# Moving part of the transposes in the attention and norm phases from PE to a DRAM regroup plus DVE block transposes, with matching host layouts and a reworked start-up

A Trainium2 kernel in Tile, reviewed for correctness before it was run.

## The reference

~~~python
import numpy as np
import jax
import jax.numpy as jnp
def _softmax(x, axis=-1):
    return jax.nn.softmax(x, axis=axis)
def _gelu(x):
    return jax.nn.gelu(x, approximate=True)
def _silu(x):
    return jax.nn.silu(x)
def _sigmoid(x):
    return jax.nn.sigmoid(x)
def _layernorm(x, axis=-1, eps=1e-05):
    m = jnp.mean(x, axis=axis, keepdims=True)
    v = jnp.var(x, axis=axis, keepdims=True)
    return (x - m) / jnp.sqrt(v + eps)
def _scatter_add(tgt, idx, src, axis=0):
    return tgt.at[idx].add(src)
def _segment_sum(src, seg, n):
    return jax.ops.segment_sum(src, seg, n)
kernel_name = 'mk_flamingo_gated_d1_seqx_r4_cdcfcd'
def setup_inputs(seed: int=0):
    np.random.seed(seed)
    _w = jnp.asarray
    def _rec_inputs():
        import jax
        import jax.numpy as jnp
        _rk = jax.random.key(seed)
        x = 7.22e-05 + 1 * jax.random.normal(jax.random.fold_in(_rk, 1), (4, 512, 512), jnp.float32)
        _lenS = 512 - jax.random.randint(jax.random.fold_in(_rk, 7), (4,), 0, max(1, 512 // 4) + 1, jnp.int32)
        _lenS2 = 512 - jax.random.randint(jax.random.fold_in(_rk, 8), (4,), 0, max(1, 512 // 4) + 1, jnp.int32)
        _ctx_1024P = jax.random.normal(jax.random.fold_in(_rk, 11), (4, 16, 256), jnp.float32)
        _ctx_1024c = jax.random.dirichlet(jax.random.fold_in(_rk, 511), 0.3 * jnp.ones((16,), jnp.float32), (4, 512))
        _ctx_1024t = jnp.einsum('bsk,bkd->bsd', _ctx_1024c, _ctx_1024P)
        _ctx_1024t = _ctx_1024t * jax.lax.rsqrt(jnp.mean(jnp.square(_ctx_1024t)) + 1e-12) * 0.953939
        ctx_1024 = 2.81802e-05 + 1.00001 * (_ctx_1024t + 0.3 * jax.random.normal(jax.random.fold_in(_rk, 611), (4, 512, 256), jnp.float32))
        _g = jax.random.normal(jax.random.fold_in(_rk, 9001), (2, 1), jnp.float32)
        _g = jnp.sign(_g) * jnp.maximum(jnp.abs(_g), 1.0) + (_g == 0) * 1.0
        g_xattn = _g[0]
        g_ffn = _g[1]
        return (x, ctx_1024, g_xattn, g_ffn)
    x, ctx_1024, g_xattn, g_ffn = _rec_inputs()
    def _L0_xattn_setup():
        import jax, jax.numpy as jnp
        import numpy as np
        key = jax.random.key(seed)
        ks = jax.random.split(key, 6)
        B, L, N, C, D = (8, 128, 512, 256, 128)
        return {'teacher_logits': jax.random.normal(ks[0], (B, L, N), dtype=jnp.float32), 'teacher_features': jax.random.normal(ks[1], (B, N, C), dtype=jnp.float32), 'Wq': jax.random.normal(ks[2], (D, C), dtype=jnp.float32) * (1.0 / np.sqrt(C)), 'bq': jnp.zeros((D,), dtype=jnp.float32), 'Wk': jax.random.normal(ks[3], (D, C), dtype=jnp.float32) * (1.0 / np.sqrt(C)), 'bk': jnp.zeros((D,), dtype=jnp.float32)}
    _L0_xattn_all = _L0_xattn_setup()
    _L0_xattn_in = {k: v for k, v in _L0_xattn_all.items() if k in ('Wq', 'bq', 'Wk', 'bk')}
    del _L0_xattn_all
    def _L0_ffn_setup():
        import jax, jax.numpy as jnp
        import numpy as np
        D = 512
        H = 352
        E = 8
        TOP_K = 2
        B, S = (4, 512)
        def _swiglu(x, Wg, Wu, Wd):
            return jax.nn.silu(x @ Wg) * (x @ Wu) @ Wd
        key = jax.random.key(seed)
        ks = jax.random.split(key, 10)
        sc = 0.02
        x = jax.random.normal(ks[0], (B, S, D), dtype=jnp.float32)
        Wg_s = jax.random.normal(ks[1], (D, H), dtype=jnp.float32) * sc
        Wu_s = jax.random.normal(ks[2], (D, H), dtype=jnp.float32) * sc
        Wd_s = jax.random.normal(ks[3], (H, D), dtype=jnp.float32) * sc
        Wg = jax.random.normal(ks[4], (E, D, H), dtype=jnp.float32) * sc
        Wu = jax.random.normal(ks[5], (E, D, H), dtype=jnp.float32) * sc
        Wd = jax.random.normal(ks[6], (E, H, D), dtype=jnp.float32) * sc
        Wr = jax.random.normal(ks[7], (D, E), dtype=jnp.float32) * sc
        br = jax.random.normal(ks[8], (E,), dtype=jnp.float32) * sc
        rb = jnp.zeros((E,), dtype=jnp.float32)
        return {'x': x, 'Wg_s': Wg_s, 'Wu_s': Wu_s, 'Wd_s': Wd_s, 'Wg': Wg, 'Wu': Wu, 'Wd': Wd, 'Wr': Wr, 'br': br, 'rb': rb}
    _L0_ffn_all = _L0_ffn_setup()
    _L0_ffn_in = {k: v for k, v in _L0_ffn_all.items() if k in ('Wg_s', 'Wu_s', 'Wd_s', 'Wg', 'Wu', 'Wd', 'Wr', 'br', 'rb')}
    del _L0_ffn_all
    return {'x': x, 'ctx_1024': ctx_1024, 'g_xattn': g_xattn, 'g_ffn': g_ffn, 'L0_xattn_Wq': _L0_xattn_in['Wq'], 'L0_xattn_bq': _L0_xattn_in['bq'], 'L0_xattn_Wk': _L0_xattn_in['Wk'], 'L0_xattn_bk': _L0_xattn_in['bk'], 'L0_ffn_Wg_s': _L0_ffn_in['Wg_s'], 'L0_ffn_Wu_s': _L0_ffn_in['Wu_s'], 'L0_ffn_Wd_s': _L0_ffn_in['Wd_s'], 'L0_ffn_Wg': _L0_ffn_in['Wg'], 'L0_ffn_Wu': _L0_ffn_in['Wu'], 'L0_ffn_Wd': _L0_ffn_in['Wd'], 'L0_ffn_Wr': _L0_ffn_in['Wr'], 'L0_ffn_br': _L0_ffn_in['br'], 'L0_ffn_rb': _L0_ffn_in['rb']}
def reference(x, ctx_1024, g_xattn, g_ffn, L0_xattn_Wq, L0_xattn_bq, L0_xattn_Wk, L0_xattn_bk, L0_ffn_Wg_s, L0_ffn_Wu_s, L0_ffn_Wd_s, L0_ffn_Wg, L0_ffn_Wu, L0_ffn_Wd, L0_ffn_Wr, L0_ffn_br, L0_ffn_rb):
    import jax
    import jax.numpy as jnp
    def _L0_xattn_ref(teacher_logits, teacher_features, Wq, bq, Wk, bk):
        import jax, jax.numpy as jnp
        import numpy as np
        query = jnp.einsum('bnc,dc->bnd', teacher_features, Wq) + bq
        key = jnp.einsum('bnc,dc->bnd', teacher_features, Wk) + bk
        energy = jnp.einsum('bnd,bmd->bnm', query, key)
        attention = jax.nn.softmax(energy, axis=-1)
        x_m = jnp.einsum('bln,bmn->blm', teacher_logits, attention)
        return x_m
    def _L0_ffn_ref(x, Wg_s, Wu_s, Wd_s, Wg, Wu, Wd, Wr, br, rb):
        import jax, jax.numpy as jnp
        import numpy as np
        D = 512
        H = 352
        E = 8
        TOP_K = 2
        B, S = (4, 512)
        def _swiglu(x, Wg, Wu, Wd):
            return jax.nn.silu(x @ Wg) * (x @ Wu) @ Wd
        shared_out = _swiglu(x, Wg_s, Wu_s, Wd_s)
        logits = x @ Wr + br + rb
        probs = jax.nn.sigmoid(logits)
        top_v, top_i = jax.lax.top_k(probs, TOP_K)
        top_v = top_v / jnp.sum(top_v, axis=-1, keepdims=True)
        w = jnp.sum(top_v[..., None] * jax.nn.one_hot(top_i, E, dtype=x.dtype), axis=-2)
        routed_out = jnp.zeros_like(x)
        for e in range(E):
            routed_out = routed_out + _swiglu(x, Wg[e], Wu[e], Wd[e]) * w[..., e:e + 1]
        return shared_out + routed_out
    x = x + jnp.tanh(g_xattn[0]) * _L0_xattn_ref(_layernorm(x, axis=-1), ctx_1024, L0_xattn_Wq, L0_xattn_bq, L0_xattn_Wk, L0_xattn_bk)
    x = x + jnp.tanh(g_ffn[0]) * _L0_ffn_ref(_layernorm(x, axis=-1), L0_ffn_Wg_s, L0_ffn_Wu_s, L0_ffn_Wd_s, L0_ffn_Wg, L0_ffn_Wu, L0_ffn_Wd, L0_ffn_Wr, L0_ffn_br, L0_ffn_rb)
    return x
_drawn_inputs = setup_inputs
def setup_inputs(seed=0):
    import zlib
    import numpy as np
    out = dict(_drawn_inputs(seed))
    spreads = {'L0_xattn_bq': (0.0, 0.1), 'L0_xattn_bk': (0.0, 0.1), 'L0_ffn_rb': (0.0, 0.1)}
    factors = {}
    for name, (base, spread) in spreads.items():
        noise = np.random.default_rng([zlib.crc32(name.encode()), seed]).standard_normal(out[name].shape)
        drawn = base * np.exp(spread * noise) if base else spread * noise
        out[name] = jnp.asarray(drawn.astype(out[name].dtype))
    for name, factor in factors.items():
        out[name] = (out[name] * factor).astype(out[name].dtype)
    return out
~~~

## The kernel before

This version passed the check below.

~~~python
from contextlib import ExitStack
import concourse.bass as bass
import concourse.tile as tile
from concourse import mybir
from concourse.bass import ts
from concourse.masks import make_identity, make_upper_triangular
from concourse._compat import with_exitstack
F32 = mybir.dt.float32
I32 = mybir.dt.int32
AF = mybir.ActivationFunctionType
ALU = mybir.AluOpType
AX = mybir.AxisListType
PSUM = bass.MemoryType.PSUM
DRAM = bass.MemoryType.DRAM
P = 128
LN_EPS = 1e-5
@with_exitstack
def flamingo_block(
    ctx: ExitStack,
    tc: tile.TileContext,
    x: bass.AP,
    xT: bass.AP,
    ctxT: bass.AP,
    g_xattn: bass.AP,
    g_ffn: bass.AP,
    wqT: bass.AP,
    bq: bass.AP,
    wkT: bass.AP,
    bk: bass.AP,
    wg_s: bass.AP,
    wu_s: bass.AP,
    wd_s: bass.AP,
    wg: bass.AP,
    wu: bass.AP,
    wd: bass.AP,
    wr: bass.AP,
    br: bass.AP,
    rb: bass.AP,
    out: bass.AP,
):
    nc = tc.nc
    B, S, D = x.shape
    _, C, N = ctxT.shape
    DA = wqT.shape[1]
    E, _, H = wg.shape
    T = B * S
    TOP_K = 2
    assert N == D and N <= 512 and S <= 512 and DA == P
    NS, ND, NCC, NN = S // P, D // P, C // P, N // P
    FT = [(f, min(P, H - f)) for f in range(0, H, P)]
    NF = len(FT)
    HF = H // P
    Q = 32
    NQ = P // Q
    HP = wd.shape[1]
    HQ = HP // NQ
    assert HP == NF * P
    JB = T // P
    assert E * JB == P
    NBLK = (TOP_K * T + E * (P - 1)) // P
    GU = ND * 2 * H
    EW = GU + NF * D
    const = ctx.enter_context(tc.tile_pool(name="const", bufs=1))
    small = ctx.enter_context(tc.tile_pool(name="small", bufs=2))
    dram = ctx.enter_context(tc.tile_pool(name="dram", bufs=1, space=DRAM))
    ps_mm = ctx.enter_context(tc.tile_pool(name="ps_mm", bufs=4, space=PSUM))
    ps_tr = ctx.enter_context(tc.tile_pool(name="ps_tr", bufs=2, space=PSUM))
    ps_out = ctx.enter_context(tc.tile_pool(name="ps_out", bufs=2, space=PSUM))
    xz_d = dram.tile([(T // P + 1) * NQ * P, D // NQ], F32, name="xz_d")
    slot_d = dram.tile([E * T, 2], F32, name="slot_d")
    wbig = const.tile([P, E * EW], F32, tag="wbig", name="wbig")
    x_all = const.tile([P, B * NS * D], F32, tag="x_all", name="x_all")
    h_all = const.tile([P, 2 * NS * H], F32, tag="h_all", name="h_all")
    class Space:
        def __init__(self, t, at):
            self.t, self.at = t, at
        def take(self, *shape):
            n = 1
            for k in shape:
                n *= k
            v = self.t[:, self.at : self.at + n]
            self.at += n
            if len(shape) == 2:
                v = v.rearrange("p (a b) -> p a b", b=shape[1])
            return v
    early = 3
    sp = Space(wbig, early * EW)
    ctx_v = [sp.take(NCC, N) for _ in range(2)]
    qT_v = [sp.take(N) for _ in range(2)]
    kT_v = [sp.take(N) for _ in range(2)]
    ex_v = [sp.take(N) for _ in range(3)]
    xT_v = [sp.take(ND, S) for _ in range(2)]
    attT_v = [sp.take(NN, N) for _ in range(2)]
    xnT_v = [sp.take(ND, S) for _ in range(2)]
    xn_v = [sp.take(D) for _ in range(4)]
    h_v = [sp.take(H) for _ in range(NS)]
    assert sp.at <= E * EW
    x_sb = [
        x_all[:, b * NS * D : (b + 1) * NS * D].rearrange("p (s d) -> p s d", d=D)
        for b in range(B)
    ]
    h_sb = [h_all[:, i * H : (i + 1) * H] for i in range(2 * NS)]
    h_sb[NS:NS] = h_v
    sp = Space(x_all, 0)
    zx_v = [sp.take(NQ, D // NQ) for _ in range(4)]
    xgT_v = [sp.take(ND, P) for _ in range(2)]
    sgr_v = h_sb[2 * NS : 2 * NS + 2]
    hr_v = [sp.take(HP) for _ in range(2)]
    zhr_v = [sp.take(NQ, HQ) for _ in range(3)]
    hTr_v = [sp.take(NF, P) for _ in range(2)]
    assert sp.at <= (B - 1) * NS * D
    def col(ap, name):
        t = const.tile([P, 1], F32, tag=name, name=name)
        nc.scalar.dma_start(out=t, in_=ap.rearrange("(d o) -> d o", o=1))
        return t
    def row(ap, n, name):
        t = const.tile([P, n], F32, tag=name, name=name)
        nc.gpsimd.dma_start(
            out=t, in_=ap.rearrange("(o n) -> o n", o=1).broadcast_to([P, n])
        )
        return t
    sp = Space(const.tile([P, 2 * NF * P], F32, tag="wqk", name="wqk"), 0)
    wq_sb, wk_sb = sp.take(NCC, DA), sp.take(NCC, DA)
    sp.at = 0
    hT_s = [sp.take(NF, P) for _ in range(2)]
    def load_context(b):
        for c in range(NCC):
            nc.sync.dma_start(out=ctx_v[b % 2][:, c, :], in_=ctxT[b, ts(c, P), :])
    def load_rows(b):
        nc.sync.dma_start(out=x_sb[b], in_=x[b].rearrange("(s p) d -> p s d", p=P))
    def load_transposed(b):
        nc.sync.dma_start(out=xT_v[b % 2], in_=xT[b].rearrange("(c p) s -> p c s", p=P))
    nc.sync.dma_start(out=wq_sb, in_=wqT.rearrange("(c p) d -> p c d", p=P))
    load_context(0)
    nc.sync.dma_start(out=wk_sb, in_=wkT.rearrange("(c p) d -> p c d", p=P))
    bq_sb = col(bq, "bq_sb")
    bk_sb = col(bk, "bk_sb")
    load_context(1)
    load_transposed(0)
    load_rows(0)
    gx_sb = row(g_xattn, 1, "gx_sb")
    gf_sb = row(g_ffn, 1, "gf_sb")
    br_sb = row(br, E, "br_sb")
    rb_sb = row(rb, E, "rb_sb")
    HR = H + E
    ws = const.tile([P, ND, H + HR], F32, tag="ws", name="ws")
    wsd = const.tile([P, NF, D], F32, tag="wsd", name="wsd")
    sp = Space(ws.rearrange("p c f -> p (c f)"), H + HR)
    y_v = [sp.take(D) for _ in range(3)]
    tab4 = sp.take(NQ, P)
    assert sp.at <= ND * (H + HR)
    def load_down(dst, src):
        nc.sync.dma_start(
            out=dst[:, :HF, :], in_=src[: HF * P, :].rearrange("(c p) d -> p c d", p=P)
        )
        if HF < NF:
            nc.sync.dma_start(out=dst[: H - HF * P, HF, :], in_=src[HF * P :, :])
    def load_shared():
        for lo, src in ((0, wg_s), (H, wu_s), (2 * H, wr)):
            nc.sync.dma_start(
                out=ws[:, :, lo : lo + src.shape[1]],
                in_=src.rearrange("(c p) f -> p c f", p=P),
            )
        load_down(wsd, wd_s)
    def load_expert(e):
        gu = wbig[:, e * EW : e * EW + GU].rearrange("p (c f) -> p c f", f=2 * H)
        nc.sync.dma_start(out=gu[:, :, :H], in_=wg[e].rearrange("(c p) f -> p c f", p=P))
        nc.sync.dma_start(out=gu[:, :, H:], in_=wu[e].rearrange("(c p) f -> p c f", p=P))
        nc.sync.dma_start(
            out=wbig[:, e * EW + GU : (e + 1) * EW].rearrange("p (c d) -> p c d", d=D),
            in_=wd[e].rearrange("(c p) d -> p c d", p=P),
        )
    def fconst(shape, name):
        return const.tile(shape, F32, tag=name, name=name)
    def iota(shape, name, pattern, channel, base=0):
        t = fconst(shape, name)
        nc.gpsimd.iota(
            t, pattern=pattern, base=base, channel_multiplier=channel,
            allow_small_or_imprecise_dtypes=True,
        )
        return t
    ident = fconst([P, P], "ident")
    make_identity(nc, ident)
    tri = fconst([P, P], "tri")
    make_upper_triangular(nc, tri, 1.0, diag=False)
    ones = fconst([P, P], "ones")
    nc.gpsimd.memset(ones, 1.0)
    rank = fconst([P, NS, E], "rank")
    first = fconst([P, NS, E], "first")
    for e in range(E):
        nc.gpsimd.memset(rank[:, :, e : e + 1], float(E - e))
        nc.gpsimd.memset(first[:, :, e : e + 1], float(e * T))
    mhalf = fconst([P, NS], "mhalf")
    nc.gpsimd.memset(mhalf, -0.5)
    token = iota([P, B * NS], "token", [[P, B * NS]], 1, base=-T)
    spare = iota([P, 1], "spare", [[0, 1]], 1, base=T)
    spare4 = fconst([P, NQ], "spare4")
    aoff = fconst([P, 1], "aoff")
    blk = iota([P, NBLK], "blk", [[1, NBLK]], 0)
    thr = fconst([P, 1], "thr")
    eoff = fconst([P, 1], "eoff")
    pcol = const.tile([P, 3], I32, tag="pcol", name="pcol")
    nc.gpsimd.iota(pcol, pattern=[[0, 3]], base=0, channel_multiplier=1)
    nc.vector.tensor_single_scalar(pcol[:, 1:2], pcol[:, 0:1], JB - 1, op=ALU.bitwise_and)
    nc.vector.tensor_scalar_mul(thr, pcol[:, 1:2], float(P))
    nc.vector.tensor_single_scalar(
        pcol[:, 2:3], pcol[:, 0:1], JB.bit_length() - 1, op=ALU.arith_shift_right
    )
    nc.vector.tensor_scalar_mul(eoff, pcol[:, 2:3], float(EW))
    nc.vector.tensor_single_scalar(pcol[:, 1:2], pcol[:, 0:1], Q - 1, op=ALU.bitwise_and)
    for q in range(NQ):
        nc.vector.tensor_scalar(
            spare4[:, q : q + 1], pcol[:, 1:2], float(NQ), float(T + q), ALU.mult, ALU.add
        )
    nc.vector.tensor_single_scalar(
        pcol[:, 2:3], pcol[:, 0:1], Q.bit_length() - 1, op=ALU.arith_shift_right
    )
    nc.vector.tensor_scalar_mul(aoff, pcol[:, 2:3], float(P))
    cum = [fconst([P, E], f"cum{b}") for b in range(B + 1)]
    nc.gpsimd.memset(cum[0], 0.0)
    zero = h_all[:, : 2 * P]
    nc.gpsimd.memset(zero, 0.0)
    def clear_scratch():
        cleared = nc.sync.dma_start(
            out=slot_d.rearrange("(b p) t -> b (p t)", p=P), in_=zero
        )
        last = xz_d[T * NQ :, :].rearrange("(p a) w -> p (a w)", p=P)
        for lo in range(0, D, 2 * P):
            nc.sync.dma_start(out=last[:, lo : lo + 2 * P], in_=zero)
            nc.sync.dma_start(out=out[T:, lo : lo + 2 * P], in_=zero)
        return cleared
    load_rows(1)
    load_transposed(1)
    load_shared()
    cleared = clear_scratch()
    tgx = fconst([P, 1], "tgx")
    tgf = fconst([P, 1], "tgf")
    nc.scalar.activation(tgx, gx_sb, AF.Tanh)
    nc.scalar.activation(tgf, gf_sb, AF.Tanh)
    bias_r = fconst([P, E], "bias_r")
    nc.vector.tensor_add(bias_r, br_sb, rb_sb)
    def transposed(src, dst, s):
        n = src.shape[1] // P
        pt = ps_tr.tile([P, n, P], F32, tag="tr", name="pt")
        for c in range(n):
            nc.tensor.transpose(pt[:, c, :], src[:, ts(c, P)], ident)
        nc.vector.tensor_copy(dst[:, :, ts(s, P)], pt)
    def stats(src, b, which):
        mv = small.tile([P, NS, 2], F32, tag=f"mv{which}", name=f"mv{which}_{b}")
        for s in range(NS):
            st = small.tile([P, 6], F32, tag=f"st{which}", name=f"st{which}_{b}_{s}")
            nc.vector.bn_stats(st, src[:, s, :])
            nc.vector.bn_aggr(mv[:, s, :], st)
        ve = small.tile([P, NS], F32, tag=f"ve{which}", name=f"ve{which}_{b}")
        nc.vector.tensor_scalar_add(ve, mv[:, :, 1], LN_EPS)
        rstd = small.tile([P, NS], F32, tag=f"rstd{which}", name=f"rstd{which}_{b}")
        power = nc.gpsimd.tensor_tensor(rstd, ve, mhalf, ALU.pow)
        return mv, rstd, power
    gain = {}
    def attention_weights(b):
        qT, kT = qT_v[b % 2], kT_v[b % 2]
        for w_sb, b_sb, dst in ((wq_sb, bq_sb, qT), (wk_sb, bk_sb, kT)):
            pp = ps_mm.tile([P, N], F32, tag="mm", name="pp")
            for c in range(NCC):
                nc.tensor.matmul(
                    pp, lhsT=w_sb[:, c, :], rhs=ctx_v[b % 2][:, c, :],
                    start=(c == 0), stop=(c == NCC - 1),
                )
            nc.scalar.activation(dst, pp, AF.Identity, bias=b_sb)
        mv, rstd, _ = stats(x_sb[b], b, 1)
        gain[b] = small.tile([P, NS], F32, tag="gain", name=f"gain_{b}")
        nc.vector.tensor_scalar_mul(gain[b], rstd, tgx)
        off = small.tile([P, NS], F32, tag="off", name=f"off_{b}")
        nc.vector.scalar_tensor_tensor(off, mv[:, :, 0], -1.0, gain[b], ALU.mult, ALU.mult)
        for m in range(NN):
            pe = ps_mm.tile([P, N], F32, tag="mm", name="pe")
            nc.tensor.matmul(pe, lhsT=qT[:, ts(m, P)], rhs=kT, start=True, stop=True)
            nmax = small.tile([P, 1], F32, tag="nmax", name=f"nmax_{b}_{m}")
            nc.vector.tensor_reduce(nmax, pe, AX.X, ALU.max, negate=True)
            ex = ex_v[(b * NN + m) % 3]
            sm = small.tile([P, 1], F32, tag="sm", name=f"sm_{b}_{m}")
            nc.scalar.activation(ex, pe, AF.Exp, bias=nmax, accum_out=sm)
            rs = small.tile([P, 1], F32, tag="rs", name=f"rs_{b}_{m}")
            nc.vector.reciprocal(rs, sm)
            nc.vector.tensor_scalar(ex, ex, rs, None, ALU.mult)
            transposed(ex, attT_v[b % 2], m)
        for s in range(NS):
            nc.scalar.activation(
                x_sb[b][:, s, :], x_sb[b][:, s, :], AF.Identity, bias=off[:, s : s + 1]
            )
    def attention_out(b):
        for s in range(NS):
            po = ps_out.tile([P, N], F32, tag="out", name="po")
            for c in range(NN):
                nc.tensor.matmul(
                    po, lhsT=xT_v[b % 2][:, c, ts(s, P)], rhs=attT_v[b % 2][:, c, :],
                    start=(c == 0), stop=(c == NN - 1),
                )
            nc.vector.scalar_tensor_tensor(
                x_sb[b][:, s, :], po, gain[b][:, s : s + 1], x_sb[b][:, s, :],
                ALU.mult, ALU.add,
            )
        mv, rstd, power = stats(x_sb[b], b, 2)
        for s in range(NS):
            xn = xn_v[s]
            nc.vector.tensor_scalar(
                xn, x_sb[b][:, s, :], mv[:, s, 0:1], rstd[:, s : s + 1],
                ALU.subtract, ALU.mult,
            )
            at = (b * NS + s) * NQ * P
            nc.gpsimd.dma_start(
                out=xz_d[at : at + NQ * P, :].rearrange("(a p) w -> p a w", p=P),
                in_=xn.rearrange("p (a w) -> p a w", a=NQ),
            )
            transposed(xn, xnT_v[b % 2], s)
        return power
    lg_b = {}
    alone = {B - 1}
    scatters = []
    def after(later, earlier, reason="written before it is read"):
        tc.add_manual_dep(
            later.ins, earlier.ins.name,
            mybir.DependencyInfo(mybir.DependencyClass.Sync, mybir.DependencyReason.DATA),
            reason=reason,
        )
    def logits(b):
        lg_b[b] = small.tile([P, NS, E], F32, tag="lg", name=f"lg_{b}")
        pr = ps_mm.tile([P, NS, E], F32, tag="mm", name="pr")
        for s in range(NS):
            for c in range(ND):
                nc.tensor.matmul(
                    pr[:, s, :], lhsT=xnT_v[b % 2][:, c, ts(s, P)], rhs=ws[:, c, 2 * H :],
                    start=(c == 0), stop=(c == ND - 1),
                )
        nc.vector.tensor_tensor(
            lg_b[b], pr,
            bias_r.rearrange("p (o e) -> p o e", o=1).broadcast_to([P, NS, E]), ALU.add,
        )
    product = {}
    def shared_hidden(b, lo=0, hi=NS):
        route_too = b not in alone
        if route_too and lo == 0:
            lg_b[b] = small.tile([P, NS, E], F32, tag="lg", name=f"lg_{b}")
        wide = HR if route_too else H
        for s in range(lo, hi):
            pg = ps_mm.tile([P, H], F32, tag="mm", name="pg")
            pu = ps_mm.tile([P, wide], F32, tag="mm", name="pu")
            for c in range(ND):
                for dst, at, n in ((pg, 0, H), (pu, H, wide)):
                    product["last"] = nc.tensor.matmul(
                        dst, lhsT=xnT_v[b % 2][:, c, ts(s, P)], rhs=ws[:, c, at : at + n],
                        start=(c == 0), stop=(c == ND - 1),
                    )
            h = h_sb[(b % 3) * NS + s]
            nc.scalar.activation(h, pg, AF.Silu)
            if route_too:
                nc.vector.tensor_add(lg_b[b][:, s, :], pu[:, H:], bias_r)
            nc.vector.tensor_mul(h, h, pu[:, :H])
    def first_max(v, b, at, k):
        m = small.tile([P, NS, 1], F32, tag=f"m{k}", name=f"m{k}_{b}")
        nc.vector.tensor_reduce(m, v, AX.X, ALU.max)
        nc.vector.tensor_tensor(at, v, m.broadcast_to([P, NS, E]), ALU.is_equal)
        nc.vector.tensor_mul(at, at, rank)
        r = small.tile([P, NS, 1], F32, tag=f"r{k}", name=f"r{k}_{b}")
        nc.vector.tensor_reduce(r, at, AX.X, ALU.max)
        nc.vector.tensor_tensor(at, at, r.broadcast_to([P, NS, E]), ALU.is_equal)
        return m
    def route(b):
        lg = lg_b[b]
        nc.vector.tensor_scalar_max(lg, lg, -87.0)
        pr = small.tile([P, NS, E], F32, tag="pr", name=f"pr_{b}")
        nc.scalar.activation(pr, lg, AF.Exp, scale=-1.0)
        nc.vector.tensor_scalar_add(pr, pr, 1.0)
        nc.vector.reciprocal(pr, pr)
        at = [small.tile([P, NS, E], F32, tag=f"at{k}", name=f"at{k}_{b}") for k in range(TOP_K)]
        m1 = first_max(pr, b, at[0], 0)
        rest = small.tile([P, NS, E], F32, tag="rest", name=f"rest_{b}")
        nc.vector.scalar_tensor_tensor(rest, at[0], -4.0, pr, ALU.mult, ALU.add)
        m2 = first_max(rest, b, at[1], 1)
        sel = small.tile([P, NS, E], F32, tag="sel", name=f"sel_{b}")
        nc.vector.tensor_add(sel, at[0], at[1])
        pre = small.tile([P, NS, E], F32, tag="pre", name=f"pre_{b}")
        nc.vector.tensor_copy(pre[:, 0, :], cum[b])
        for s in range(NS):
            dst = pre[:, s + 1, :] if s + 1 < NS else cum[b + 1]
            nc.vector.tensor_add(dst, pre[:, s, :], sel[:, s, :])
        return at, m1, m2, sel, pre
    def places(b, at, m1, m2, sel, pre):
        pl = ps_mm.tile([P, NS * E], F32, tag="mm", name="pl")
        for i, (l, r) in enumerate(((tri, sel), (ones, pre))):
            p = nc.tensor.matmul(
                pl, lhsT=l, rhs=r.rearrange("p s e -> p (s e)"),
                start=(i == 0), stop=(i == 1),
            )
            after(p, product["last"], "the routing takes its time")
        place = small.tile([P, NS, E], F32, tag="place", name=f"place_{b}")
        nc.vector.tensor_add(place, pl.rearrange("p (s e) -> p s e", e=E), first)
        tot = small.tile([P, NS, 1], F32, tag="tot", name=f"tot_{b}")
        nc.vector.tensor_add(tot, m1, m2)
        nc.vector.reciprocal(tot, tot)
        nc.vector.tensor_scalar_mul(tot, tot, tgf)
        todo = []
        for k, m in enumerate((m1, m2)):
            nc.vector.tensor_mul(at[k], at[k], place)
            pos = small.tile([P, NS, 1], F32, tag=f"pos{k}", name=f"pos{k}_{b}")
            nc.vector.tensor_reduce(pos, at[k], AX.X, ALU.add)
            posi = small.tile([P, NS], I32, tag=f"posi{k}", name=f"posi{k}_{b}")
            nc.vector.tensor_copy(posi, pos.rearrange("p s o -> p (s o)"))
            low = small.tile([P, NS], I32, tag=f"low{k}", name=f"low{k}_{b}")
            nc.vector.tensor_single_scalar(low, posi, P - 1, op=ALU.bitwise_and)
            ent = small.tile([P, NS, 2], F32, tag=f"ent{k}", name=f"ent{k}_{b}")
            nc.vector.tensor_tensor(
                ent[:, :, 0], token[:, b * NS : (b + 1) * NS], low, ALU.subtract
            )
            nc.vector.tensor_mul(
                ent[:, :, 1], m.rearrange("p s o -> p (s o)"), tot.rearrange("p s o -> p (s o)")
            )
            todo += [(ent[:, s, :], posi[:, s : s + 1]) for s in range(NS)]
        return todo
    def scatter_places(todo, behind=None):
        for what, where in todo:
            sc = nc.gpsimd.indirect_dma_start(
                out=slot_d, in_=what,
                out_offset=bass.IndirectOffsetOnAxis(ap=where, axis=0),
                in_offset=None,
            )
            tc.declare_no_dep(sc.ins, group="places", reason="no two tokens share a place")
            tc.add_to_no_dep_group("places", sc.ins)
            after(sc, cleared)
            if behind is not None:
                after(sc, behind, "it delays less there")
            scatters.append(sc)
    def hidden_transposed(h, hT):
        pt = ps_tr.tile([P, NF, P], F32, tag="tr", name="ph")
        for j, (f, n) in enumerate(FT):
            nc.tensor.transpose(pt[:n, j, :], h[:, f : f + n], ident)
        nc.vector.tensor_copy(hT[:, :HF, :], pt[:, :HF, :])
        if HF < NF:
            n = FT[-1][1]
            nc.scalar.copy(hT[:n, HF, :], pt[:n, HF, :])
    def down(hT, wdj, sizes):
        po = ps_out.tile([P, D], F32, tag="out", name="po")
        for j, n in enumerate(sizes):
            product["last"] = nc.tensor.matmul(
                po, lhsT=hT[:n, j, :], rhs=wdj(j, n), start=(j == 0), stop=(j == NF - 1)
            )
        return po
    def shared_turned(b, s):
        hidden_transposed(h_sb[(b % 3) * NS + s], hT_s[s % 2])
    def shared_down(b, s):
        po = down(hT_s[s % 2], lambda j, n: wsd[:n, j, :], [n for _, n in FT])
        xs = x_sb[b][:, s, :]
        done = nc.vector.scalar_tensor_tensor(xs, po, tgf, xs, ALU.mult, ALU.add)
        nc.sync.dma_start(out=out[(b * NS + s) * P : (b * NS + s + 1) * P, :], in_=xs)
        return done
    def shared_out(b, lo=0, hi=NS):
        if lo == 0:
            shared_turned(b, 0)
        for s in range(lo, hi):
            if s + 1 < NS:
                shared_turned(b, s + 1)
            done = shared_down(b, s)
        return done
    todo = []
    for i in range(B):
        attention_weights(i)
        if i + 2 < B:
            load_context(i + 2)
            load_rows(i + 2)
        if i < early:
            load_expert(i)
        if i > 0:
            power = attention_out(i - 1)
            if i + 1 < B:
                load_transposed(i + 1)
            scatter_places(todo, power)
        if i >= 2:
            shared_hidden(i - 2)
            todo = places(i - 2, *route(i - 2))
    power = attention_out(B - 1)
    scatter_places(todo, power)
    load_expert(3)
    load_expert(4)
    shared_hidden(B - 2, 0, NS - 1)
    logits(B - 1)
    shared_hidden(B - 2, NS - 1)
    routed = route(B - 2)
    shared_out(0, 0, 2)
    scatter_places(places(B - 2, *routed))
    routed = route(B - 1)
    shared_out(0, 2)
    load_expert(5)
    shared_hidden(B - 1, 0, 1)
    scatter_places(places(B - 1, *routed))
    shared_hidden(B - 1, 1)
    load_expert(6)
    done = shared_out(1)
    load_expert(7)
    cum_b = fconst([P, E, JB], "cum_b")
    nc.vector.tensor_copy(
        cum_b, cum[B].rearrange("p (e o) -> p e o", o=1).broadcast_to([P, E, JB])
    )
    pn = ps_mm.tile([P, 1], F32, tag="mm", name="pn")
    nc.tensor.matmul(
        pn, lhsT=cum_b.rearrange("p e j -> p (e j)"), rhs=ones[:, 0:1], start=True, stop=True
    )
    used = fconst([P, 1], "used")
    nc.vector.tensor_tensor(used, pn, thr, ALU.is_gt)
    pb = ps_mm.tile([P, 1], F32, tag="mm", name="pb")
    nc.tensor.matmul(pb, lhsT=tri, rhs=used, start=True, stop=True)
    total = ps_mm.tile([1, 1], F32, tag="mm", name="total")
    nc.tensor.matmul(total, lhsT=used, rhs=ones[:, 0:1], start=True, stop=True)
    total_i = const.tile([1, 1], I32, tag="total_i", name="total_i")
    nc.vector.tensor_copy(total_i, total)
    at_b = fconst([P, 1], "at_b")
    nc.vector.tensor_copy(at_b, pb)
    pick = fconst([P, NBLK], "pick")
    nc.vector.tensor_scalar(pick, blk, at_b, used, ALU.is_equal, ALU.mult)
    pw = ps_mm.tile([1, NBLK], F32, tag="mm", name="pw")
    nc.tensor.matmul(pw, lhsT=eoff, rhs=pick, start=True, stop=True)
    eoff_i = const.tile([1, NBLK], I32, tag="eoff_i", name="eoff_i")
    nc.vector.tensor_copy(eoff_i, pw)
    tab = ws[:, 0, : 2 * P].rearrange("p (a b) -> p a b", b=2)
    got = nc.gpsimd.dma_start(
        out=tab.rearrange("b p t -> b (p t)"), in_=slot_d.rearrange("(b p) t -> b (p t)", p=P)
    )
    for sc in scatters:
        after(got, sc)
    pi = ps_mm.tile([P, 2, NBLK], F32, tag="mm", name="pi")
    for t in range(2):
        nc.tensor.matmul(pi[:, t, :], lhsT=tab[:, :, t], rhs=pick, start=True, stop=True)
    idx = const.tile([P, NBLK], I32, tag="idx", name="idx")
    nc.vector.tensor_scalar(idx, pi[:, 0, :], spare, None, ALU.add)
    wts = fconst([P, NBLK], "wts")
    nc.vector.tensor_copy(wts, pi[:, 1, :])
    pq = ps_mm.tile([P, NQ, NBLK], F32, tag="mm", name="pq")
    for q in range(NQ):
        spread = nc.vector.tensor_copy(
            tab4[:, q, :].rearrange("k (a j) -> k a j", j=Q),
            tab[:, :, 0].rearrange("k (o j b) -> k o j b", o=1, b=NQ)[:, :, :, q]
            .broadcast_to([P, NQ, Q]),
        )
        after(spread, done, "the list comes in meanwhile")
        nc.tensor.matmul(pq[:, q, :], lhsT=tab4[:, q, :], rhs=pick, start=True, stop=True)
    idx4 = const.tile([P, NQ, NBLK], I32, tag="idx4", name="idx4")
    for q in range(NQ):
        nc.vector.tensor_scalar(
            idx4[:, q, :], pq[:, q, :], spare4[:, q : q + 1], None, ALU.add
        )
    tile4 = const.tile([P, NQ, NBLK], I32, tag="tile4", name="tile4")
    nc.vector.tensor_single_scalar(
        tile4, idx4, P.bit_length() - 1, op=ALU.arith_shift_right
    )
    nc.vector.scalar_tensor_tensor(
        idx4, tile4, float((NQ - 1) * P), idx4, ALU.mult, ALU.add
    )
    nc.vector.tensor_scalar(idx4, idx4, aoff, None, ALU.add)
    shared_out(B - 2)
    done = shared_out(B - 1, 0, NS - 2)
    def at(indices):
        return bass.IndirectOffsetOnAxis(ap=indices, axis=0)
    def gather(i, behind=None, z=None):
        z = zx_v[i % 4] if z is None else z
        for q in range(NQ):
            g = nc.gpsimd.indirect_dma_start(
                out=z[:, q, :], out_offset=None,
                in_=xz_d, in_offset=at(idx4[:, q, i : i + 1]),
            )
            if behind is not None:
                after(g, behind, "not too many at once")
    def regroup(src, z, by):
        nc.sync.dma_start(
            out=by.rearrange("(a p) w -> p a w", p=P), in_=src.rearrange("p (a w) -> p a w", a=NQ)
        )
        nc.sync.dma_start(
            out=z.rearrange("p b w -> p (b w)"), in_=by.rearrange("(p b) w -> p (b w)", b=NQ)
        )
    def turn(z, dst):
        return nc.vector.transpose(
            dst.rearrange("p c (j b) -> p b c j", b=NQ), z.rearrange("p b (c i) -> p b c i", i=Q)
        )
    for h in hr_v:
        nc.gpsimd.memset(h[:, H:], 0.0)
    n_used = nc.values_load(total_i[0:1, 0:1], min_val=0, max_val=NBLK)
    NEAR = 3
    SURE = NBLK - 2
    base = {}
    def block_hidden(i, xgT=None):
        xgT = xgT_v[i % 2] if xgT is None else xgT
        base[i] = nc.tensor.value_load(
            eoff_i[0:1, i : i + 1], min_val=0, max_val=(E - 1) * EW
        )
        pg = ps_mm.tile([P, H], F32, tag="mm", name="rg")
        pu = ps_mm.tile([P, H], F32, tag="mm", name="ru")
        def part(cs):
            for c in cs:
                for dst, lo in ((pg, 0), (pu, H)):
                    nc.tensor.matmul(
                        dst, lhsT=xgT[:, c, :],
                        rhs=wbig[:, bass.ds(base[i] + (c * 2 * H + lo), H)],
                        start=(c == 0), stop=(c == ND - 1),
                    )
        def finish():
            sg, h = sgr_v[i % 2], hr_v[i % 2]
            silu = nc.scalar.activation(sg, pg, AF.Silu)
            if i < SURE - NEAR:
                nc.vector.tensor_mul(h[:, :H], sg, pu)
                return silu
            full = H // HQ
            to = h.rearrange("p (c a i) -> p a c i", a=NQ, i=Q)
            for a, n, w in ((0, full, HQ), (full, 1, H - full * HQ)):
                x2, y2 = (
                    v[:, a * HQ : a * HQ + n * w].rearrange("p (a c i) -> p a c i", a=n, i=Q)
                    for v in (sg, pu)
                )
                nc.vector.tensor_mul(to[:, a : a + n, : w // Q, :], x2, y2)
            return silu
        return part, finish
    def block_out(i, po):
        y = y_v[i % 3]
        nc.scalar.activation(y, po, AF.Copy, scale=wts[:, i : i + 1])
        nc.gpsimd.indirect_dma_start(
            out=out, in_=y, out_offset=at(idx[:, i : i + 1]), in_offset=None, compute_op=ALU.add
        )
    def block_turned(i):
        return turn(zx_v[i % 4], xgT_v[i % 2])
    def hidden_moved(i):
        regroup(
            hr_v[i % 2], zhr_v[i % 3],
            dram.tile([NQ * P, HQ], F32, tag=f"by{HQ}", name="by", bufs=4),
        )
    gather(0)
    gather(1)
    turned = block_turned(0)
    after(turned, done, "the rows come in meanwhile")
    gather(2, turned)
    def hidden_transposed_near(i):
        pt = ps_tr.tile([P, NF, P], F32, tag="tr", name="pt")
        for c in range(NF):
            nc.tensor.transpose(pt[:, c, :], hr_v[i % 2][:, ts(c, P)], ident)
        nc.vector.tensor_copy(hTr_v[i % 2], pt)
    def block_second(k):
        po = down(
            hTr_v[k % 2], lambda j, n: wbig[:, bass.ds(base[k] + (GU + j * D), D)], [P] * NF
        )
        block_out(k, po)
    def spare_blocks():
        sp = Space(wsd.rearrange("p c d -> p (c d)"), 0)
        zs = [sp.take(NQ, D // NQ) for _ in range(SURE, NBLK)]
        xgT = sp.take(ND, P)
        with tc.If(n_used > SURE):
            for i in range(SURE, NBLK):
                gather(i, z=zs[i - SURE])
            for i in range(SURE, NBLK):
                turn(zs[i - SURE], xgT)
                part, finish = block_hidden(i, xgT)
                part(range(ND))
                finish()
                hidden_transposed_near(i)
                block_second(i)
    last = SURE - 1
    for i in range(last):
        part, finish = block_hidden(i)
        part(range(ND))
        if i >= 2:
            turn(zhr_v[(i - 2) % 3], hTr_v[i % 2])
        nxt = block_turned(i + 1)
        if i == 0:
            after(nxt, turned, "its rows come later")
        silu = finish()
        if i < SURE - NEAR:
            hidden_moved(i)
        if i >= 2:
            block_second(i - 2)
        else:
            shared_out(B - 1, NS - 2 + i, NS - 1 + i)
        if i + 3 < SURE:
            gather(i + 3, silu)
        if i == last // 2:
            spare_blocks()
    part, finish = block_hidden(last)
    hidden_transposed_near(last - 2)
    block_second(last - 2)
    part([0])
    hidden_transposed_near(last - 1)
    block_second(last - 1)
    part(range(1, ND))
    finish()
    hidden_transposed_near(last)
    block_second(last)
def kernel(**inputs):
    import numpy as np
    import concourse.bacc as bacc
    from concourse.bass_utils import run_bass_kernel_spmd
    a = {k: np.asarray(v) for k, v in inputs.items()}
    def chunks(w):
        n = -(-w.shape[1] // 128) * 128
        w = np.pad(w, ((0, 0), (0, n - w.shape[1]), (0, 0)))
        return w[:, np.arange(n).reshape(4, n // 128, 32).transpose(1, 0, 2).reshape(-1), :]
    given = {
        "x": a["x"],
        "xT": a["x"].transpose(0, 2, 1),
        "ctxT": a["ctx_1024"].transpose(0, 2, 1),
        "g_xattn": a["g_xattn"],
        "g_ffn": a["g_ffn"],
        "wqT": a["L0_xattn_Wq"].T,
        "bq": a["L0_xattn_bq"],
        "wkT": a["L0_xattn_Wk"].T,
        "bk": a["L0_xattn_bk"],
    }
    for k in ("Wg_s", "Wu_s", "Wd_s", "Wg", "Wu", "Wd", "Wr", "br", "rb"):
        w = a["L0_ffn_" + k]
        given[k] = chunks(w) if w.ndim == 3 else w
    nc = bacc.Bacc("TRN2", target_bir_lowering=False, num_devices=1)
    arrays, args = {}, []
    for k, v in given.items():
        arrays[f"in_{k}"] = np.ascontiguousarray(v)
        args.append(
            nc.dram_tensor(
                f"in_{k}", v.shape, mybir.dt.from_np(v.dtype), kind="ExternalInput"
            ).ap()
        )
    b, s, d = a["x"].shape
    y = nc.dram_tensor("out_x", (b * s + P, d), F32, kind="ExternalOutput").ap()
    with tile.TileContext(nc) as tc:
        flamingo_block(tc, *args, y)
    r = run_bass_kernel_spmd(nc, [arrays], core_ids=[0])
    return r.results[0]["out_x"][: b * s].reshape(b, s, d)
~~~

## The change

The change takes most 128x128 transposes of the attention and norm phases off PE. The softmax weights of the last two batches and the normalised rows of the first three batches now go through DRAM in quarters and are finished by 32x32 block transposes on VectorE. That path yields the contraction rows in a permuted order, so the host permutes `xT[2:]`, `Wg_s`, `Wu_s` and `Wr` to match. At the start, PE is kept busy by zero matmuls, the q/k weights move to the ACT queue, and later loads are held behind them.

~~~diff
--- before.py
+++ after.py
@@ -85,11 +85,10 @@
             return v
     early = 3
     sp = Space(wbig, early * EW)
     ctx_v = [sp.take(NCC, N) for _ in range(2)]
-    qT_v = [sp.take(N) for _ in range(2)]
-    kT_v = [sp.take(N) for _ in range(2)]
-    ex_v = [sp.take(N) for _ in range(3)]
+    qT, kT = sp.take(N), sp.take(N)
+    ex_v = [sp.take(N) for _ in range(NN)]
     xT_v = [sp.take(ND, S) for _ in range(2)]
     attT_v = [sp.take(NN, N) for _ in range(2)]
     xnT_v = [sp.take(ND, S) for _ in range(2)]
     xn_v = [sp.take(D) for _ in range(4)]
@@ -108,8 +107,19 @@
     hr_v = [sp.take(HP) for _ in range(2)]
     zhr_v = [sp.take(NQ, HQ) for _ in range(3)]
     hTr_v = [sp.take(NF, P) for _ in range(2)]
     assert sp.at <= (B - 1) * NS * D
+    def after(later, earlier, reason="written before it is read"):
+        tc.add_manual_dep(
+            later.ins, earlier.ins.name,
+            mybir.DependencyInfo(mybir.DependencyClass.Sync, mybir.DependencyReason.DATA),
+            reason=reason,
+        )
+    zero = h_all[:, : 2 * P]
+    nc.vector.memset(zero, 0.0)
+    idle = ps_out.tile([P, 2 * P], F32, tag="out", name="idle")
+    for _ in range(4):
+        nc.tensor.matmul(idle, lhsT=zero[:, :P], rhs=zero, start=True, stop=True)
     def col(ap, name):
         t = const.tile([P, 1], F32, tag=name, name=name)
         nc.scalar.dma_start(out=t, in_=ap.rearrange("(d o) -> d o", o=1))
         return t
@@ -123,22 +133,23 @@
     wq_sb, wk_sb = sp.take(NCC, DA), sp.take(NCC, DA)
     sp.at = 0
     hT_s = [sp.take(NF, P) for _ in range(2)]
     def load_context(b):
-        for c in range(NCC):
+        return [
             nc.sync.dma_start(out=ctx_v[b % 2][:, c, :], in_=ctxT[b, ts(c, P), :])
+            for c in range(NCC)
+        ]
     def load_rows(b):
-        nc.sync.dma_start(out=x_sb[b], in_=x[b].rearrange("(s p) d -> p s d", p=P))
+        return nc.sync.dma_start(out=x_sb[b], in_=x[b].rearrange("(s p) d -> p s d", p=P))
     def load_transposed(b):
-        nc.sync.dma_start(out=xT_v[b % 2], in_=xT[b].rearrange("(c p) s -> p c s", p=P))
-    nc.sync.dma_start(out=wq_sb, in_=wqT.rearrange("(c p) d -> p c d", p=P))
+        return nc.sync.dma_start(out=xT_v[b % 2], in_=xT[b].rearrange("(c p) s -> p c s", p=P))
+    nc.scalar.dma_start(out=wq_sb, in_=wqT.rearrange("(c p) d -> p c d", p=P))
     load_context(0)
-    nc.sync.dma_start(out=wk_sb, in_=wkT.rearrange("(c p) d -> p c d", p=P))
+    wk_in = nc.scalar.dma_start(out=wk_sb, in_=wkT.rearrange("(c p) d -> p c d", p=P))
     bq_sb = col(bq, "bq_sb")
     bk_sb = col(bk, "bk_sb")
-    load_context(1)
-    load_transposed(0)
-    load_rows(0)
+    for load in (*load_context(1), load_transposed(0), load_rows(0)):
+        after(load, wk_in, "what PE waits for comes first")
     gx_sb = row(g_xattn, 1, "gx_sb")
     gf_sb = row(g_ffn, 1, "gf_sb")
     br_sb = row(br, E, "br_sb")
     rb_sb = row(rb, E, "rb_sb")
@@ -217,10 +228,8 @@
     )
     nc.vector.tensor_scalar_mul(aoff, pcol[:, 2:3], float(P))
     cum = [fconst([P, E], f"cum{b}") for b in range(B + 1)]
     nc.gpsimd.memset(cum[0], 0.0)
-    zero = h_all[:, : 2 * P]
-    nc.gpsimd.memset(zero, 0.0)
     def clear_scratch():
         cleared = nc.sync.dma_start(
             out=slot_d.rearrange("(b p) t -> b (p t)", p=P), in_=zero
         )
@@ -255,11 +264,21 @@
         nc.vector.tensor_scalar_add(ve, mv[:, :, 1], LN_EPS)
         rstd = small.tile([P, NS], F32, tag=f"rstd{which}", name=f"rstd{which}_{b}")
         power = nc.gpsimd.tensor_tensor(rstd, ve, mhalf, ALU.pow)
         return mv, rstd, power
+    def to_quarters(src, by):
+        nc.gpsimd.dma_start(
+            out=by.rearrange("(a p) w -> p a w", p=P), in_=src.rearrange("p (a w) -> p a w", a=NQ)
+        )
+    def from_quarters(by, z):
+        nc.sync.dma_start(out=z, in_=by.rearrange("(p b) w -> p (b w)", b=NQ))
+    def turn(z, dst):
+        return nc.vector.transpose(
+            dst.rearrange("p c (j b) -> p b c j", b=NQ), z.rearrange("p b (c i) -> p b c i", i=Q)
+        )
+    AT_ONCE = 2
     gain = {}
     def attention_weights(b):
-        qT, kT = qT_v[b % 2], kT_v[b % 2]
         for w_sb, b_sb, dst in ((wq_sb, bq_sb, qT), (wk_sb, bk_sb, kT)):
             pp = ps_mm.tile([P, N], F32, tag="mm", name="pp")
             for c in range(NCC):
                 nc.tensor.matmul(
@@ -271,59 +290,83 @@
         gain[b] = small.tile([P, NS], F32, tag="gain", name=f"gain_{b}")
         nc.vector.tensor_scalar_mul(gain[b], rstd, tgx)
         off = small.tile([P, NS], F32, tag="off", name=f"off_{b}")
         nc.vector.scalar_tensor_tensor(off, mv[:, :, 0], -1.0, gain[b], ALU.mult, ALU.mult)
+        moved = []
         for m in range(NN):
             pe = ps_mm.tile([P, N], F32, tag="mm", name="pe")
             nc.tensor.matmul(pe, lhsT=qT[:, ts(m, P)], rhs=kT, start=True, stop=True)
             nmax = small.tile([P, 1], F32, tag="nmax", name=f"nmax_{b}_{m}")
             nc.vector.tensor_reduce(nmax, pe, AX.X, ALU.max, negate=True)
-            ex = ex_v[(b * NN + m) % 3]
+            ex = ex_v[m]
             sm = small.tile([P, 1], F32, tag="sm", name=f"sm_{b}_{m}")
             nc.scalar.activation(ex, pe, AF.Exp, bias=nmax, accum_out=sm)
             rs = small.tile([P, 1], F32, tag="rs", name=f"rs_{b}_{m}")
             nc.vector.reciprocal(rs, sm)
-            nc.vector.tensor_scalar(ex, ex, rs, None, ALU.mult)
-            transposed(ex, attT_v[b % 2], m)
+            done = nc.vector.tensor_scalar(ex, ex, rs, None, ALU.mult)
+            if b < AT_ONCE:
+                transposed(ex, attT_v[b % 2], m)
+            else:
+                moved.append((ex, dram.tile([NQ * P, N // NQ], F32, tag="bya", name="bya", bufs=NN)))
+                to_quarters(*moved[-1])
+        for ex, by in moved:
+            from_quarters(by, ex)
         for s in range(NS):
             nc.scalar.activation(
                 x_sb[b][:, s, :], x_sb[b][:, s, :], AF.Identity, bias=off[:, s : s + 1]
             )
-    def attention_out(b):
+        return done
+    def attention_weights_turned(b, behind):
+        for m in range(NN):
+            t = turn(
+                ex_v[m].rearrange("p (b w) -> p b w", b=NQ), attT_v[b % 2][:, :, ts(m, P)]
+            )
+            after(t, behind, "they come in meanwhile")
+    def attention_out(b, between={}):
         for s in range(NS):
             po = ps_out.tile([P, N], F32, tag="out", name="po")
             for c in range(NN):
                 nc.tensor.matmul(
                     po, lhsT=xT_v[b % 2][:, c, ts(s, P)], rhs=attT_v[b % 2][:, c, :],
                     start=(c == 0), stop=(c == NN - 1),
                 )
-            nc.vector.scalar_tensor_tensor(
+            add = nc.vector.scalar_tensor_tensor(
                 x_sb[b][:, s, :], po, gain[b][:, s : s + 1], x_sb[b][:, s, :],
                 ALU.mult, ALU.add,
             )
+            if s in between:
+                between[s](add)
         mv, rstd, power = stats(x_sb[b], b, 2)
         for s in range(NS):
             xn = xn_v[s]
-            nc.vector.tensor_scalar(
+            done = nc.vector.tensor_scalar(
                 xn, x_sb[b][:, s, :], mv[:, s, 0:1], rstd[:, s : s + 1],
                 ALU.subtract, ALU.mult,
             )
             at = (b * NS + s) * NQ * P
-            nc.gpsimd.dma_start(
-                out=xz_d[at : at + NQ * P, :].rearrange("(a p) w -> p a w", p=P),
-                in_=xn.rearrange("p (a w) -> p a w", a=NQ),
-            )
-            transposed(xn, xnT_v[b % 2], s)
-        return power
+            to_quarters(xn, xz_d[at : at + NQ * P, :])
+            if b == B - 1:
+                nc.scalar.copy(
+                    ex_v[s].rearrange("p (c a i) -> p a c i", a=NQ, i=Q),
+                    xn.rearrange("p (a c i) -> p a c i", a=NQ, i=Q),
+                )
+                transposed(ex_v[s], xnT_v[b % 2], s)
+        if b < B - 1:
+            for s in range(NS):
+                at = (b * NS + s) * NQ * P
+                from_quarters(xz_d[at : at + NQ * P, :], xn_v[s])
+        return power, done
+    def normed_turned(b, lo, hi):
+        def turns(behind):
+            for s in range(lo, hi):
+                t = turn(
+                    xn_v[s].rearrange("p (b w) -> p b w", b=NQ), xnT_v[b % 2][:, :, ts(s, P)]
+                )
+                after(t, behind, "they come in meanwhile")
+        return turns
     lg_b = {}
     alone = {B - 1}
     scatters = []
-    def after(later, earlier, reason="written before it is read"):
-        tc.add_manual_dep(
-            later.ins, earlier.ins.name,
-            mybir.DependencyInfo(mybir.DependencyClass.Sync, mybir.DependencyReason.DATA),
-            reason=reason,
-        )
     def logits(b):
         lg_b[b] = small.tile([P, NS, E], F32, tag="lg", name=f"lg_{b}")
         pr = ps_mm.tile([P, NS, E], F32, tag="mm", name="pr")
         for s in range(NS):
@@ -462,23 +505,29 @@
             done = shared_down(b, s)
         return done
     todo = []
     for i in range(B):
-        attention_weights(i)
+        weighted = attention_weights(i)
         if i + 2 < B:
             load_context(i + 2)
             load_rows(i + 2)
         if i < early:
             load_expert(i)
+        if i == 3:
+            normed_turned(1, 0, NS)(weighted)
         if i > 0:
-            power = attention_out(i - 1)
+            power, done = attention_out(
+                i - 1, {1: normed_turned(0, 0, 2), 2: normed_turned(0, 2, NS)} if i == 2 else {}
+            )
+            if i >= AT_ONCE:
+                attention_weights_turned(i, done)
             if i + 1 < B:
                 load_transposed(i + 1)
             scatter_places(todo, power)
         if i >= 2:
             shared_hidden(i - 2)
             todo = places(i - 2, *route(i - 2))
-    power = attention_out(B - 1)
+    power, _ = attention_out(B - 1, {1: normed_turned(B - 2, 0, 2), 2: normed_turned(B - 2, 2, NS)})
     scatter_places(todo, power)
     load_expert(3)
     load_expert(4)
     shared_hidden(B - 2, 0, NS - 1)
@@ -574,12 +623,8 @@
         )
         nc.sync.dma_start(
             out=z.rearrange("p b w -> p (b w)"), in_=by.rearrange("(p b) w -> p (b w)", b=NQ)
         )
-    def turn(z, dst):
-        return nc.vector.transpose(
-            dst.rearrange("p c (j b) -> p b c j", b=NQ), z.rearrange("p b (c i) -> p b c i", i=Q)
-        )
     for h in hr_v:
         nc.gpsimd.memset(h[:, H:], 0.0)
     n_used = nc.values_load(total_i[0:1, 0:1], min_val=0, max_val=NBLK)
     NEAR = 3
@@ -696,11 +741,12 @@
     def chunks(w):
         n = -(-w.shape[1] // 128) * 128
         w = np.pad(w, ((0, 0), (0, n - w.shape[1]), (0, 0)))
         return w[:, np.arange(n).reshape(4, n // 128, 32).transpose(1, 0, 2).reshape(-1), :]
+    xT = a["x"].transpose(0, 2, 1)
     given = {
         "x": a["x"],
-        "xT": a["x"].transpose(0, 2, 1),
+        "xT": np.concatenate([xT[:2], chunks(xT[2:])]),
         "ctxT": a["ctx_1024"].transpose(0, 2, 1),
         "g_xattn": a["g_xattn"],
         "g_ffn": a["g_ffn"],
         "wqT": a["L0_xattn_Wq"].T,
@@ -709,9 +755,13 @@
         "bk": a["L0_xattn_bk"],
     }
     for k in ("Wg_s", "Wu_s", "Wd_s", "Wg", "Wu", "Wd", "Wr", "br", "rb"):
         w = a["L0_ffn_" + k]
-        given[k] = chunks(w) if w.ndim == 3 else w
+        if w.ndim == 3:
+            w = chunks(w)
+        elif k in ("Wg_s", "Wu_s", "Wr"):
+            w = chunks(w[None])[0]
+        given[k] = w
     nc = bacc.Bacc("TRN2", target_bir_lowering=False, num_devices=1)
     arrays, args = {}, []
     for k, v in given.items():
         arrays[f"in_{k}"] = np.ascontiguousarray(v)
~~~

## The check

The check is the build for the chip, then a run in the instruction-level simulator with its race detector on. The run must end, and the outputs must be finite and agree with the reference within bounds. The ways it can end:

A. it passes
B. a data race: two accesses to the same memory (SBUF, PSUM or DRAM) that nothing orders, a PSUM bank conflict among them
C. a semaphore race: a wait that different increments can meet, or an increment or clear that is not ordered with a wait and can change what the wait sees
D. deadlock or hang: instructions wait on each other for ever, whether the build finds the cycle, the simulator stops, or the run times out
E. NaN or inf turns up in an output or on the way
F. wrong values: finite, but they differ from the reference by more than the check allows
G. a read of memory that was never written or still holds another tile's data, or an access out of bounds
H. the build refuses the kernel: no space, an operand or instruction that the hardware rules do not allow, or a check of the builder such as low-precision accumulation
I. the chip stops the program with an error

## The review, before the run

**Row order (greatest risk).** `to_quarters` puts `src[p, a*128+w]` in row `a*128+p`. `from_quarters` gives partition `a*32+j` the rows `4p..4p+3`, so `z[a*32+j, b, w] = src[4j+b, a*128+w]`. `turn` then writes `dst[a*32+i, c, 4j+b] = src[4j+b, a*128+c*32+i]`. `chunks` with n = 512 puts original row `a*128+c*32+i` at `c*128+a*32+i`. The two orders agree.
- Attention: batches 0 and 1 use PE transposes with plain `xT[:2]`. Batches 2 and 3 use `turn` with `chunks(xT[2:])`. `AT_ONCE = 2` matches the split.
- FFN: `xnT` is permuted for b = 0..2 by `turn`. For b = 3, `nc.scalar.copy` writes `ex_v[s][c*128+a*32+i] = xn[a*128+c*32+i]` before the PE transpose, which gives the same order.
- `Wg_s`, `Wu_s` and `Wr` are all permuted on D, without padding. `Wd_s` stays plain, because the shared hidden is still transposed on PE.

**`xn_v` (four buffers shared by all batches).** A turn for batch b must be coded before `attention_out(b+1)` overwrites the rows.
- b = 0 turns inside `attention_out(1)` after s = 1 and s = 2, before its `xn` writes.
- b = 1 turns at i = 3, before `attention_out(2)`.
- b = 2 turns inside `attention_out(3)`.

Each turn also comes before the matching `shared_hidden`. `xnT_v[0]` is rewritten for b = 2 after `shared_hidden(0)`, and `xnT_v[1]` for b = 3 after `shared_hidden(1)`.

**`ex_v` and `bya`.** The SBUF tile goes out by a GpSimd DMA and comes back by an SP DMA into the same bytes. Tile sees both the DRAM RAW and the SBUF WAR. `bya` has `bufs=NN` = 4, and four tiles are live per batch. All four of b = 2 are read back before b = 3 writes, in code order. Exp of b = 3 follows the turns of b = 2. The b = 3 `scalar.copy` follows the turns of b = 3.

**`attT_v`, `qT`, `kT`.** `attT_v[0]` is rewritten for b = 2 after `attention_out(0)`, and `attT_v[1]` for b = 3 after `attention_out(1)`. The now single `qT` and `kT` cost overlap only.

**Arena.** 2048+1024+2048+3·4096+2048+1408 = 20864, within 21760. `xnT` ends at 30464, exactly where expert 7 starts. `load_expert(6)` is issued after the last read of `xnT`. `load_expert(7)` comes after `shared_out(1)`, the last user of `h_v`. Experts 3 and 4 cover only ctx, q/k, ex and part of xT, all dead by then.

**PSUM.** `idle` takes one of the two `out` slots, is written only by PE and is never read. Its slot frees after its four matmuls. The banks remain 4+2+2 = 8.

**Zero tile.** The memset is now early and on VectorE. PE and the clearing DMAs read it, and `shared_hidden(0)` overwrites it later as a tracked WAR.

**Deadlock.** Every new `after` points to an instruction coded earlier: `wk_in`, `add`, `weighted`, or the last norm op. No tag has more live tiles in code order than slots, so neither the edges nor the slots form a cycle. `wk_in` itself waits for nothing on the ACT queue.

**Operands.** The turn into `attT_v[..][:, :, ts(m, P)]` has strides b = 1, c = 512, j = 4. The old `xgT` form had c = 128, which merges with j. The new output therefore needs three real free dims. The Trainium skill's SBUF page describes a 4-D operand layout, so this should be legal, and the 32-element block order is the same. All 128 partitions take part, so no quadrant mismatch arises.

**Uninitialised reads.** The four turns per batch cover every column of `xnT` and `attT`. `from_quarters` reads only `xz_d` rows that were just written. `xz_d`'s spare rows are still cleared.

**Numerics.** Only the order of fp32 sums changes. Copies and block transposes move values unchanged.

The place that deserves the least trust is the reuse of `xn_v` across the DRAM round trip, together with the strided `turn` destination. Both hold by the trace above.

Chances: A 0.88, B 0.025, C 0.005, D 0.02, E 0.005, F 0.035, G 0.01, H 0.015, I 0.005.

Forecast: A.

## The result

The version passed the check. It also gave the right result on a Trainium2 chip.

## Why

**The row order agrees on both sides of every product.** `to_quarters` and `from_quarters` put row `4j+b`, quarter `a`, at partition `a*32+j`. `turn` then gives `dst[a*32+i, c, 4j+b] = src[4j+b, a*128+c*32+i]`. The host's `chunks` puts original row `a*128+c*32+i` at `c*128+a*32+i`, the row that chunk `c`, partition `a*32+i` loads. The version before already used this `turn` with `chunks` for the routed experts and passed, so the mapping itself was not new.

**The split by batch matches.** `if b < AT_ONCE` leaves batches 0 and 1 on PE with plain rows, and `np.concatenate([xT[:2], chunks(xT[2:])])` permutes the other two. Moving only one of the two boundaries would pair attention weights with the wrong logits and give finite wrong values.

**The FFN has one shared weight layout for all four batches.** Batches 0 to 2 get the permuted rows from `normed_turned`. The last batch still uses PE, so the `nc.scalar.copy` under `if b == B - 1` reorders the columns first. Without that copy only the last batch would be wrong. Leaving `Wr` out of `("Wg_s", "Wu_s", "Wr")` would spoil the routing of every batch.

**The single set `xn_v` is turned before it is overwritten.** Tile follows code order, so the danger is a turn coded too late, which would read the next batch's rows without any race.
- Batch 0 turns inside `attention_out(1)`, after the adds of s = 1 and s = 2 and before that call's norm writes.
- Batch 1 turns at `if i == 3`, before `attention_out(2)`.
- Batch 2 turns inside the last `attention_out`.

Each is also coded before its `shared_hidden`, and after the last reader of the `xnT_v` half that it rewrites.

**`ex_v` makes a round trip into its own bytes.** The outgoing DMA reads it, the incoming DMA writes it, and the turn reads it. All three are coded in that order on tracked tiles. Batch 3's exponentials come after `attention_weights_turned(2, ...)`, and the last copy into `ex_v` comes after batch 3's turns. Going from three buffers to `NN` matters here: all four live until their turns, so index `(b * NN + m) % 3` would have lost one.

**DMA order through DRAM.** The write goes out from GpSimd and the read from SP. The Trainium skill's DMA page says that only the completion semaphore orders two such transfers. Here Tile places that wait, because `bya` and `xz_d` are pool tiles.

**Space and slots.** The arena needs 20864 of 21760 elements. `bya` has `bufs=NN` = 4, and four tiles are live per batch. `idle` uses one `out` slot for four matmuls that nobody reads. Every `after` points to earlier code, so these edges close no cycle.

**Not settled.** The runs show that the whole version gives the right result on the inputs that were checked. No run leaves out the copy, an `after` edge or a host permutation, so the effects of those slips are worked out from the code (not run). Nothing shown gives the time before or after.

## On a chip

A simulator pass leaves open how DMAs on several engines really overlap in the DRAM round trip; the Trainium skill's DMA page says that sharing an engine or queue does not order them. Here the chip run also gave the right result, but no timing is shown, so whether the change or the `idle` matmuls gain anything stays open.

## The review in hindsight

The deciding step was the index derivation under "Row order": it carried one element from `src` through DRAM and `turn`, then compared the result with `chunks`, and "The two orders agree." It then checked the mapping per batch, including the odd one, where `nc.scalar.copy` followed by a PE transpose stands in for the turn. The `xn_v` list closed the other serious risk by placing each batch's turn against the next batch's norm writes.

One gap is real but small. "Only the order of fp32 sums changes" stops before the router. The permuted `Wr` changes the summation order of the logits, and `route` makes a hard top-2 choice from them, so a near tie could pick another expert. The check passed, so no such flip went past the bounds on these inputs, but the review should have named the risk. It could also have noted that the earlier passing version already used the `turn` and `chunks` pair, which lowers the doubt about the mapping.

## What to carry to other kernels

When a transpose is replaced by a block transpose with a regroup, follow one element with general indices to its final partition and column, and check that every operand contracted with it has the same row order. List each batch or trip that still takes the old path and find what makes its row order agree with the operands it is contracted with. When one set of buffers is read late, place the late read against the next overwrite in code order, because automatic ordering keeps whatever order was coded, right or wrong.
